# A change to a kernel

A Trainium2 kernel in raw Bass. Each change is traced through the code before it is run; then its result is given, and at the end why.

## The inputs

From the reference program:

~~~python
kernel_name = 'mk_xattn_seq_d1_seqx_r2_3ba68d'
~~~

The reference program's inputs, by name, type and shape:

~~~text
x: float32 [2, 2048, 512]
ctx_1024: float32 [2, 154, 512]
mask_BxS2_ik0: int32 [2, 154]
L0_xattn_ln0_w: float32 [512]
L0_xattn_ln0_b: float32 [512]
L0_xattn_qkv_w: float32 [1536, 512]
L0_xattn_sa_proj_w: float32 [512, 512]
L0_xattn_ln1_w: float32 [512]
L0_xattn_ln1_b: float32 [512]
L0_xattn_q_w: float32 [512, 512]
L0_xattn_k_w: float32 [512, 512]
L0_xattn_v_w: float32 [512, 512]
L0_xattn_ca_proj_w: float32 [512, 512]
L0_xattn_ln2_w: float32 [512]
L0_xattn_ln2_b: float32 [512]
L0_xattn_fc1_w: float32 [2048, 512]
L0_xattn_fc1_b: float32 [2048]
L0_xattn_fc2_w: float32 [512, 2048]
L0_xattn_fc2_b: float32 [512]
~~~

## The kernel

This version passes the check below. Parts that the changes do not touch are left out, as marked.

~~~python
import math
from contextlib import ExitStack
import concourse.bass as bass
from concourse import mybir
P = 128
ALU = mybir.AluOpType
ACT = mybir.ActivationFunctionType
F32 = mybir.dt.float32
F32R = mybir.dt.float32r
I32 = mybir.dt.int32
AX_X = mybir.AxisListType.X
HEAD_DIM = 32
HEADS_PER_GROUP = P // HEAD_DIM
TOK = 512
SUB = TOK // P
# ... lines 16 to 24 left out
    def sbuf(self, name, shape, dtype=F32):
        return self.stack.enter_context(self.nc.sbuf_tensor(f"{self.phase}_{name}", shape, dtype))
    def psum(self, name, shape):
        return self.stack.enter_context(self.nc.psum_tensor(f"{self.phase}_{name}", shape, F32))
    def sem(self, name):
        self.sems.append(self.nc.alloc_semaphore(f"{self.phase}_{name}"))
        return self.sems[-1]
# ... lines 32 to 435 left out
    second = first = 0
# ... lines 437 to 489 left out
def attention_phase(nc, name, q_t, k_t, v, out, keys, tiles_per_stage, mask_rows=None):
# ... lines 491 to 496 left out
    stages_per_group = tokens // batches // span
    groups = batches * groups_per_batch
    stages = groups * stages_per_group
    heads = HEADS_PER_GROUP
    scale = 1.0 / math.sqrt(HEAD_DIM)
    masked = mask_rows is not None
    base = 3 * HEAD_DIM
    score_rows = base + (2 if masked else 0)
    exp_rows = score_rows + 2
    long = keys >= TOK
    n_k = -(-keys // P)
# ... lines 508 to 518 left out
    ring = 3 if long else 2
    n_items = len(items)
    per_head = n_items // heads
# ... lines 522 to 524 left out
    p_slots = 8 if long else 4
# ... lines 526 to 530 left out
    n_sums = len(sum_ends)
# ... lines 532 to 546 left out
        at = 2 * sum_ends[p][1] + sum_lag
# ... lines 548 to 556 left out
    at = schedule.index(("first", n_parts - 1, 1))
# ... lines 558 to 564 left out
        at, (what, n, of) = schedule.index(after), job
# ... lines 566 to 573 left out
        last_sum = [job for job in schedule if job[0] == "add_up" and job[1] == (r + 1) * sums_per_tile - 1][0]
        of = last_sum[2]
# ... lines 576 to 589 left out
        what, number, of = job
# ... lines 591 to 600 left out
            if what == "second" and number == heads * (steps - n_k + tiles[-1]) + heads - 1:
                traffic.append((n, "k", j, of))
            if what == "weigh" and number == steps - n_k + tiles[-1]:
# ... lines 604 to 606 left out
    with ExitStack() as stack:
        m = Memory(nc, stack, name)
        k_move = m.sbuf("k_move", [P, heads, keys], F32R)
        k_hold = m.sbuf("k_hold", [P, heads, keys], F32R)
        q_hold = m.sbuf("q_hold", [P, heads, span], F32R)
        q_move = m.sbuf("q_move", [P, 2, heads, span], F32R)
        v_sb = m.sbuf("v_sb", [P, n_k, P])
        expo = m.sbuf("expo", [P, p_slots, heads, TOK])
        pair_sum = m.sbuf("pair_sum", [P, pair_slots, heads, TOK])
# ... lines 616 to 619 left out
        max_high = m.sbuf("max_high", [n_max, P], F32R)
        max_low = m.sbuf("max_low", [n_max, P], F32R)
# ... lines 622 to 625 left out
        first = m.psum("first", [P, ring, TOK])
        second = m.psum("second", [P, ring, TOK])
# ... lines 628 to 632 left out
        k_move_loaded = [m.sem(f"k_move_loaded{h}") for h in range(len(head_sets))]
        k_hold_loaded = [m.sem(f"k_hold_loaded{j}") for j in range(len(sets))]
        v_loaded = [m.sem(f"v_loaded{j}") for j in range(len(sets))]
        q_hold_loaded = [m.sem(f"q_hold_loaded{h}") for h in range(len(head_sets))]
        q_move_loaded = m.sem("q_move_loaded")
        max_loaded = m.sem("max_loaded")
        first_done = m.sem("first_done")
        first_read = m.sem("first_read")
# ... lines 641 to 643 left out
        second_done = m.sem("second_done")
# ... lines 645 to 647 left out
        total_done = m.sem("total_done")
# ... lines 649 to 651 left out
        mean_done = m.sem("mean_done")
        out_stored = [m.sem(f"out_stored{u}") for u in range(2)]
        waits_passed = m.sem("waits_passed")
        def ge(eng, sem, value, alone=False):
            if isinstance(value, int) and value <= 0:
                return
            if alone and not isinstance(value, int):
                wait_alone(eng, sem, value, waits_passed)
            else:
                eng.wait_ge(sem, value)
        k_count = 16 * (3 + masked)
        n_constants = 2 + masked
        with nc.Block() as block:
            @block.sync
            def _(sp):
                def stacked(dst, src, parts, rows, cols, sem):
                    for j, part in enumerate(parts):
                        sp.dma_start(dst[j * HEAD_DIM:(j + 1) * HEAD_DIM].bitcast(F32),
                                     src[part, rows, cols].rearrange("(a d) t -> d a t", d=HEAD_DIM)).then_inc(sem, 16)
                def group_of(g):
                    return g // groups_per_batch, g % groups_per_batch
                def mask_of(b, n_heads, k0, n):
                    return mask_rows[b, :, k0:k0 + n].unsqueeze(1).to_broadcast([2, n_heads, n])
                def load_k_move(g, h):
                    b, group = group_of(g)
                    a, n = head_sets[h][0], len(head_sets[h])
                    stacked(k_move[:, a:a + n], k_t, (0, 0, 1), bass.ds(group * P + a * HEAD_DIM, n * HEAD_DIM),
                            bass.ds(b * keys, keys), k_move_loaded[h])
                    if masked:
                        sp.dma_start(k_move[base:base + 2, a:a + n].bitcast(F32), mask_of(b, n, 0, keys)).then_inc(
                            k_move_loaded[h], 16)
                def load_k_hold(g, j):
                    b, group = group_of(g)
                    k0, n = sets[j][0] * width, len(sets[j]) * width
                    stacked(k_hold[:, :, k0:k0 + n], k_t, (0, 0, 1), bass.ds(group * P, P),
                            bass.ds(b * keys + k0, n), k_hold_loaded[j])
                    if masked:
                        sp.dma_start(k_hold[base:base + 2, :, k0:k0 + n].bitcast(F32), mask_of(b, heads, k0, n)).then_inc(
                            k_hold_loaded[j], 16)
# ... lines 691 to 696 left out
                def query_slice(i, r=0, n=span):
                    b, group = group_of(i // stages_per_group)
                    return group, bass.ds(b * (tokens // batches) + (i % stages_per_group) * span + r * TOK, n)
                def load_q_hold(i, h):
                    group, cols = query_slice(i)
                    a, n = head_sets[h][0], len(head_sets[h])
                    stacked(q_hold[:, a:a + n], q_t, (0, 1, 0), bass.ds(group * P + a * HEAD_DIM, n * HEAD_DIM), cols,
                            q_hold_loaded[h])
                def load_q_move(i):
                    group, cols = query_slice(i)
                    stacked(q_move[:, i % 2], q_t, (0, 1, 0), bass.ds(group * P, P), cols, q_move_loaded)
                def load_max(i):
                    ge(sp, first_read, n_reads * (i + 1), alone=True)
                    for row, src in ((score_rows, max_high), (score_rows + 1, max_low)):
                        sp.dma_start(q_move[row:row + 1, i % 2].rearrange("o a (s t) -> o (a s) t", t=P).bitcast(F32),
                                     src[:].bitcast(F32)).then_inc(max_loaded, 16)
                def store_out(i, r):
                    n = i * r_tiles + r
                    ge(sp, mean_done, n + 1, alone=True)
                    group, cols = query_slice(i, r, TOK)
                    sp.dma_start(out[bass.ds(group * P, P), cols], mean[:, r % n_acc]).then_inc(out_stored[r % n_acc], 16)
                def stage(i, g, qt):
# ... lines 719 to 721 left out
                    new_next = (qt + 1) % stages_per_group == 0 and not last
                    new_after = (qt + 2) % stages_per_group == 0 and not last2
                    after = (i + 2) // stages_per_group if isinstance(i, int) or stages_per_group == 1 else g + 1
# ... lines 725 to 754 left out
                for h in range(len(head_sets)):
# ... lines 756 to 758 left out
                    sp.wait_ge(first_done, per_head * (head_sets[h][-1] + 1))
# ... lines 760 to 775 left out
                for u in range(n_acc):
                    sp.wait_ge(out_stored[u], 16 * stages * r_tiles // n_acc)
            @block.gpsimd
            def _(pool):
                make_identity(nc, pool, identity, ident_done)
                pool.wait_ge(ident_done, 2)
                nc.gpsimd.memset(k_hold[base:base + 4].bitcast(F32), -1.0).then_inc(second_constants, 1)
                for u in range(2):
                    pool.wait_ge(second_constants, u + 1)
                    nc.gpsimd.memset(q_move[base:base + 4, u].bitcast(F32), 1.0).then_inc(second_constants, 1)
                pool.wait_ge(second_constants, 3)
                def add_pairs(i):
                    for n, (what, p) in enumerate(pool_ops):
                        if what == "pair":
# ... lines 790 to 794 left out
                            nc.gpsimd.tensor_tensor(pair_sum[0:width, p % pair_slots], expo[0:width, t % p_slots],
                                                    expo[0:width, (t + 1) % p_slots], ALU.add).then_inc(pool_done, 1)
                        else:
                            a, b = sum_ends[p]
                            ge(pool, pool_done, len(pool_ops) * i + n)
                            nc.gpsimd.tensor_tensor(pair_sum[0:width, a % pair_slots], pair_sum[0:width, a % pair_slots],
                                                    pair_sum[0:width, b % pair_slots], ALU.add).then_inc(pool_done, 1)
# ... lines 802 to 805 left out
            def _(pe):
                def first_pass(i, part):
                    n, half = part // parts, part % parts
                    a, s, k0 = items[n]
# ... lines 810 to 824 left out
                    if half == parts - 1:
                        mm.then_inc(first_done, 1)
                def turn_max(i):
                    ge(pe, row_max_done, i + 1)
                    nc.tensor.transpose(first[0:n_turned, 0, 0:P], row_max[:], identity[:]).then_inc(turned, 1)
                def second_pass(i, n):
                    t, a = n // heads, n % heads
                    r, k = t // n_k, t % n_k
                    if a == 0 and r == 0:
                        for j, tiles in enumerate(sets):
                            if k == tiles[0]:
                                ge(pe, k_hold_loaded[j], k_count * (i // stages_per_group + 1))
                    if n == 0:
                        ge(pe, q_move_loaded, 48 * (i + 1))
                        ge(pe, max_loaded, 32 * (i + 1))
                    held = n - ring if n >= ring else (heads * steps - 1 - n) // ring * ring + n - heads * steps
                    ge(pe, exp_done, heads * steps * i + held + 1)
                    nc.tensor.matmul(second[0:width, n % ring], k_hold[0:exp_rows, a, k * width:(k + 1) * width],
                                     q_move[0:exp_rows, i % 2, a, r * TOK:(r + 1) * TOK],
                                     start=True, stop=True).then_inc(second_done, 1)
                def weigh(i, t):
                    r, k = t // n_k, t % n_k
                    if r == 0:
                        for j, tiles in enumerate(sets):
                            if k == tiles[0]:
                                ge(pe, v_loaded[j], 16 * (i // stages_per_group + 1))
                    if k == 0:
                        ge(pe, weighted_read, i * r_tiles + r - n_acc + 1)
                    ge(pe, exp_done, heads * (steps * i + t) + heads)
                    for a in range(heads):
                        cols = slice(a * HEAD_DIM, (a + 1) * HEAD_DIM)
                        mm = nc.tensor.matmul(weighted[cols, r % n_acc], v_sb[0:width, k, cols],
                                              expo[0:width, t % p_slots, a], start=k == 0, stop=k == n_k - 1)
                    mm.then_inc(weighted_done, 1)
                def add_up(i, p):
                    r, k = p // sums_per_tile, p % sums_per_tile
                    a, b = sum_ends[p]
                    op = pool_ops.index(("sum", p) if b > a else ("pair", a))
                    slot = a % pair_slots
                    if k == 0:
                        ge(pe, sums_read, i * r_tiles + r - n_acc + 1)
                    ge(pe, pool_done, len(pool_ops) * i + op + 1)
                    for a in range(heads):
                        cols = slice(a * HEAD_DIM, (a + 1) * HEAD_DIM)
                        mm = nc.tensor.matmul(total[cols, r % n_acc], ones[0:width], pair_sum[0:width, slot, a],
                                              start=k == 0, stop=k == sums_per_tile - 1)
                    mm.then_inc(total_done, 1)
# ... lines 872 to 938 left out
            def _(dve):
                if masked:
                    nc.vector.memset(q_hold[base:base + 2].bitcast(F32), 1.0).then_inc(first_constants, 1)
# ... lines 942 to 944 left out
                def maxima(i, n):
                    a, s, k0 = items[n]
                    ge(dve, first_done, n_items * i + n + 1)
                    if long:
# ... lines 949 to 951 left out
                        nc.vector.tensor_reduce(part_max[:, a * r_tiles * SUB + s, k:k + 1], first[:, n % ring],
                                                AX_X, ALU.max).then_inc(first_read, 1)
                    else:
                        if n == 0:
                            ge(dve, turned, i)
                        at = a * r_tiles * SUB + s
                        nc.vector.tensor_reduce(
                            row_max[:, at:at + 2], first[:, n % ring, 0:2 * keys].rearrange("p (s k) -> p s k", k=keys),
                            AX_X, ALU.max).then_inc(first_read if n < n_items - 1 else row_max_done, 1)
                def split_max(i):
# ... lines 962 to 967 left out
                    nc.vector.tensor_copy(max_high[:], first[0:n_max, 0, 0:P]).then_inc(max_high_done, 1)
                    ge(dve, max_high_done, i + 1)
                    nc.vector.tensor_tensor(max_low[:], first[0:n_max, 0, 0:P], max_high[:].bitcast(F32),
                                            ALU.subtract).then_inc(first_read, 1 if long else 2)
                def divide(i, r, part):
                    n = i * r_tiles + r
                    if part < 2:
                        ge(dve, sums_read, n + 1)
                        ge(dve, mean_done, n)
                        cols = slice(part * (TOK // 2), (part + 1) * (TOK // 2))
                        nc.vector.reciprocal(inverse[:, cols], sums[:, cols]).then_inc(inverse_done, 1)
                    else:
# ... lines 980 to 983 left out
                        nc.vector.tensor_tensor(mean[:, u], unscaled[:], inverse[:], ALU.mult).then_inc(mean_done, 1)
# ... lines 985 to 999 left out
                for n in range(n_items):
# ... lines 1001 to 1003 left out
                with dve.Fori(1, stages - 1) as i:
                    stage(i, True, True)
                stage(stages - 1, True, False)
                for what, n, _ in tail:
                    if what == "divide":
                        for part in range(3):
                            divide(stages - 1, n, part)
def self_phase(nc, name, q_t, k_t, v, out, batches):
    tokens, features = q_t.shape[2], q_t.shape[1]
    keys = tokens // batches
    heads = HEADS_PER_GROUP
    groups_per_batch = features // P
    stages_per_group = keys // TOK
    groups = batches * groups_per_batch
    stages = groups * stages_per_group
    scale = 1.0 / math.sqrt(HEAD_DIM)
    base = 3 * HEAD_DIM
    exp_rows = base + 2
    n_k = keys // P
    n_items = heads * SUB * (keys // TOK)
    per_head = n_items // heads
# ... lines 1025 to 1032 stand in the diff
    ring = 3
# ... lines 1034 to 1043 stand in the diff
    def reads_until(i, n):
        if n < turn_after:
            return n_reads * i + n + (1 if isinstance(i, int) and i == 0 else 0)
        return n_reads * i + n + 1
    def reads_until_turned(i):
        if isinstance(i, int) and i == stages - 1:
            return n_reads * (i + 1)
        return n_reads * (i + 1) + turn_after
    def slot_free(i, slot, before):
        earlier = [n for n in range(before) if in_ring[n] == slot]
        turn = slot == turn_slot and before > turn_after
        if not earlier or (turn and earlier[-1] < turn_after):
            if turn:
                return reads_until_turned(i - 1) if not (isinstance(i, int) and i == 0) else 0
            if isinstance(i, int) and i == 0:
                return 0
            return reads_until(i - 1, [n for n in range(n_items) if in_ring[n] == slot][-1])
        return reads_until(i, earlier[-1])
    first_of = [[] for _ in range(blocks)]
    for n in range(n_items):
        at = n + ahead
# ... lines 1065 to 1074 stand in the diff
        half_sum = m.sbuf("half_sum", [P, 2, heads, TOK])
        ones = m.sbuf("ones", [P, HEAD_DIM])
        identity = m.sbuf("identity", [P, P])
        part_max = m.sbuf("part_max", [P, n_max, keys // TOK])
        row_max = m.sbuf("row_max", [P, n_max])
        max_high = m.sbuf("max_high", [n_max, P], F32R)
        max_low = m.sbuf("max_low", [n_max, P], F32R)
        unscaled = m.sbuf("unscaled", [P, TOK])
        mean = m.sbuf("mean", [P, TOK])
        first = m.psum("first", [P, ring, TOK])
        second = m.psum("second", [P, ring, TOK])
        weighted = m.psum("weighted", [P, TOK])
        total = m.psum("total", [P, TOK])
# ... lines 1088 to 1098 stand in the diff
        row_max_done = m.sem("row_max_done")
        turned = m.sem("turned")
        max_high_done = m.sem("max_high_done")
        second_done = m.sem("second_done")
        exp_done = m.sem("exp_done")
        pair_done = m.sem("pair_done")
        half_added = [m.sem(f"half_added{u}") for u in range(2)]
        weighted_done = m.sem("weighted_done")
        total_done = m.sem("total_done")
        weighted_read = m.sem("weighted_read")
        inverse_done = m.sem("inverse_done")
        mean_done = m.sem("mean_done")
        out_stored = m.sem("out_stored")
        waits_passed = m.sem("waits_passed")
        def ge(eng, sem, value, alone=False):
            if isinstance(value, int) and value <= 0:
                return
            if alone and not isinstance(value, int):
                wait_alone(eng, sem, value, waits_passed)
            else:
                eng.wait_ge(sem, value)
        with nc.Block() as block:
            @block.sync
            def _(sp):
                def stacked(dst, src, parts, rows, cols, sem):
                    for j, part in enumerate(parts):
                        sp.dma_start(dst[j * HEAD_DIM:(j + 1) * HEAD_DIM].bitcast(F32),
# ... lines 1126 to 1292 stand in the diff
                    for a in range(heads):
                        cols = slice(a * HEAD_DIM, (a + 1) * HEAD_DIM)
                        mm = nc.tensor.matmul(weighted[cols], v_sb[:, t, cols], expo[:, t % p_slots, a],
                                              start=t == 0, stop=t == n_k - 1)
                    mm.then_inc(weighted_done, 1)
# ... lines 1298 to 1344 stand in the diff
                    t, a = n // heads, n % heads
# ... lines 1346 to 1367 stand in the diff
                nc.vector.memset(ones[:], 1.0).then_inc(ones_done, 1)
                def maxima(i, n):
                    a, s, k0 = items[n]
                    ge(dve, first_done, n_items * i + n + 1)
                    if n == 0:
                        ge(dve, row_max_done, i)
                    k = k0 // TOK
                    nc.vector.tensor_reduce(part_max[:, a * SUB + s, k:k + 1], first[:, in_ring[n]], AX_X,
                                            ALU.max).then_inc(first_read, 1)
                    if n == n_items - 1:
                        ge(dve, first_read, reads_until(i, n))
                        ge(dve, turned, i)
                        nc.vector.tensor_reduce(row_max[:], part_max[:], AX_X, ALU.max).then_inc(row_max_done, 1)
                def split_max(i):
                    ge(dve, max_loaded, 32 * i)
                    ge(dve, turned, i + 1)
                    nc.vector.tensor_copy(max_high[:], first[0:n_max, turn_slot, 0:P]).then_inc(max_high_done, 1)
                    ge(dve, max_high_done, i + 1)
                    nc.vector.tensor_tensor(max_low[:], first[0:n_max, turn_slot, 0:P], max_high[:].bitcast(F32),
                                            ALU.subtract).then_inc(first_read, 1)
                def invert(i, part):
                    if part == 0:
                        ge(dve, total_done, n_sums * (i + 1))
                    cols = slice(part * (TOK // pieces), (part + 1) * (TOK // pieces))
                    nc.vector.reciprocal(total[:, cols], total[:, cols]).then_inc(inverse_done, 1)
                def divide(i):
                    ge(dve, inverse_done, pieces * (i + 1))
                    ge(dve, weighted_read, i + 1)
                    ge(dve, out_stored, 16 * i)
                    nc.vector.tensor_tensor(mean[:], total[:], unscaled[:], ALU.mult).then_inc(mean_done, 1)
                def period(i, with_last, with_next, with_after):
                    for j in range(blocks):
                        for at in range(per_block):
                            of, n = first_of[j][at]
                            if with_next if of == 1 else with_after:
# ... lines 1403 to 1411 stand in the diff
                for n in range(turn_after):
                    maxima(1, n)
                split_max(0)
                for n in range(turn_after, ahead):
                    maxima(1, n)
                period(0, False, True, True)
                with dve.Fori(1, stages - 2) as i:
                    period(i, True, True, True)
                period(stages - 2, True, True, False)
                period(stages - 1, True, False, False)
                for part in range(pieces):
                    invert(stages - 1, part)
                divide(stages - 1)
def context_phase(nc, ctx_t, mask, k_w, v_w, k_t, v, mask_rows):
    dim, keys = ctx_t.shape
    batches, batch_keys = mask.shape
    chunks = dim // P
    pieces = next(n for n in range(-(-keys // P), keys) if keys % n == 0)
    piece = keys // pieces
    assert keys <= TOK
    with ExitStack() as stack:
# ... lines 1433 to 1436 left out
        c_raw = m.sbuf("c_raw", [P, chunks, keys])
# ... lines 1438 to 1457 left out
        with nc.Block() as block:
            @block.sync
            def _(sp):
# ... lines 1461 to 1465 left out
                for part, src in ((0, bias_high), (1, bias_low)):
                    sp.dma_start(mask_rows[:, part], src[:].bitcast(F32)).then_inc(stored, 16)
                for g in range(chunks):
                    sp.wait_ge(result_ready, g + 1)
                    for part, src in ((0, k_high), (1, k_low)):
                        sp.dma_start(k_t[part, g * P:(g + 1) * P, :], src[:, g].bitcast(F32)).then_inc(stored, 16)
# ... lines 1472 to 1474 left out
                sp.wait_ge(stored, 16 * (2 + 2 * chunks + pieces))
            @block.scalar
            def _(act):
# ... lines 1478 to 1482 left out
                for g in range(chunks):
                    act.wait_ge(product_done, g + 1)
                    nc.scalar.activation(k_high[:, g], result[:, g, 0:keys], ACT.Copy).then_inc(k_high_done, 1)
            @block.vector
            def _(dve):
# ... lines 1488 to 1494 left out
                nc.vector.tensor_scalar(bias[:], mask_raw[:], -1.0, 1.0, ALU.mult, ALU.add).then_inc(bias_done, 1)
# ... lines 1496 to 1510 left out
            def _(pe):
                pe.wait_ge(split_done, 2)
                for g in range(chunks):
                    for c in range(chunks):
                        cols = slice(g * P, (g + 1) * P)
# ... lines 1516 to 1519 left out
                for n in range(pieces):
                    for c in range(chunks):
                        cols = slice(n * piece, (n + 1) * piece)
# ... lines 1523 to 1525 left out
def mlp_phase(nc, x_in, xn, w1, b1, w2, b2, out):
# ... lines 1527 to 1533 left out
    ring = 4
    slots = 2
    with ExitStack() as stack:
# ... lines 1537 to 1578 left out
        with nc.Block() as block:
            @block.sync
            def _(sp):
                x_view = x_in.rearrange("(t s p) d -> t p s d", p=P, s=SUB)
                out_view = out.rearrange("(t s p) d -> t p s d", p=P, s=SUB)
                def load_norm(t, u):
                    for part, to in ((0, xt_high), (1, xt_low)):
                        sp.dma_start(to[:, u].bitcast(F32), xn[part].rearrange("(c p) t -> p c t", p=P)[
                            :, :, bass.ds(t * TOK, TOK)]).then_inc(xn_loaded[u], 16)
                def load_x(t, u):
                    sp.dma_start(x[:, u], x_view[t]).then_inc(x_loaded[u], 16)
                def load_set(k):
# ... lines 1591 to 1593 left out
                    if k % 2 == 0:
                        src = w1.rearrange("(c p) n -> p c n", p=P)[:, :, j * per_set * P:(j + 1) * per_set * P]
                    else:
                        src = w2.rearrange("(k p) n -> p k n", p=P)[:, j * per_set:(j + 1) * per_set]
                    sp.dma_start(raw[:, k % 2], src).then_inc(w_loaded[k % 2], 16)
# ... lines 1599 to 1620 left out
            def _(pe):
                def first_product(t, u, j):
# ... lines 1623 to 1626 left out
                    if not (isinstance(t, int) and t == 0 and j < ring):
                        pe.wait_ge(gelu_done, steps * t + j - ring + 1)
                    cols = slice(j % per_set * P, (j % per_set + 1) * P)
# ... lines 1630 to 1634 left out
                def second_product(t, j):
# ... lines 1636 to 1638 left out
                    for s in range(SUB):
                        if j == 0 and not (isinstance(t, int) and t == 0):
                            pe.wait_ge(out_done, SUB * (t - 1) + s + 1)
                        cols = slice(s * P, (s + 1) * P)
# ... lines 1643 to 1657 left out
            def _(act):
# ... lines 1659 to 1664 left out
                def split_high(k):
                    act.wait_ge(w_loaded[k % 2], 16 * (k // 2 + 1))
                    to = w1_high if k % 2 == 0 else w2_high
                    nc.scalar.activation(to[:, k // 2], raw[:, k % 2], ACT.Copy).then_inc(w_high_done, 1)
# ... lines 1669 to 1678 left out
            def _(dve):
# ... lines 1680 to 1687 left out
                def add_bias(t, u):
                    dve.wait_ge(x_loaded[u], 16 * (t // 2 + 1))
                    for s in range(SUB):
                        nc.vector.tensor_tensor(x[:, u, s], x[:, u, s], b2_row[:], ALU.add).then_inc(bias_added, 1)
# ... lines 1692 to 1715 left out
def transformer_block(nc, x, ctx_t, mask, ln0_w, ln0_b, wq, wk, wv, sa_w, ln1_w, ln1_b, cq_w, ck_w, cv_w, ca_w,
# ... lines 1717 to 1721 left out
    q_t = scratch("q_t", [2, dim, tokens])
    k_t = scratch("k_t", [2, dim, tokens])
# ... lines 1724 to 1774 left out
~~~

## The check

Each version is built for the chip and then run in the instruction-level simulator with its race detector on. The run must end, and the outputs must be finite and agree with the reference within bounds. A version can fail by a data race, a semaphore race, a deadlock, NaN or inf, wrong values, a read of memory that it has not written, or a refusal by the build. The simulator fills memory that was never written with NaN and refuses most reads of bytes that still belong to an earlier tile. The race detector takes semaphore waits and drains, with what follows from them, as order. Queue order serves between TensorE's matmuls and transposes, except in the row-tile case below; on another engine it does not order a compute instruction's write after an earlier compute instruction's read, whatever the distance. It also counts as data races, when nothing orders them, two engines on one PSUM bank and 32-partition quadrant, reads included; two matmuls from different row tiles of one tiling mode into one bank and quadrant; and two Pool instructions in which different Q7 cores both read or both write the same 16 partitions, the cores being counted from each operand's start partition. A wait on an engine's compute instruction covers its earlier compute instructions. Most reads of SBUF or PSUM bytes last written under another tensor's name are refused, padding included.

## Change 1, to the kernel above

~~~diff
--- before.py
+++ after.py
@@ -1025,8 +1025,8 @@
     n_max = heads * SUB
     n_reads = n_items + 1
     n_seconds = heads * n_k
-    blocks = n_k
-    per_block = heads
+    blocks = n_k // 2
+    per_block = 2 * heads
     firsts_per_block = n_items // blocks
     ahead = per_head
     turn_after = 2
@@ -1034,10 +1034,13 @@
     p_slots = 8
     pieces = 4
     k_set = n_k // 4
+    q_slots = 4
+    round_stages = 2 * stages_per_group
+    rounds = stages // round_stages
     n_pairs = n_k // 2
     n_sums = 2
-    adds_per_stage = n_pairs // 2 - 1
-    sums_after = {4: [(-1, 0), (-1, 1)]}
+    n_adds = n_pairs + 1
+    late_sum, early_sum, invert_from, max_sent = 2, 7, 3, 6
     items = [(a, s, k0) for a in range(heads) for s in range(SUB) for k0 in range(0, keys, TOK)]
     in_ring = [0, 1] + [(n + turn_after) % ring for n in range(turn_after, n_items)]
     turn_slot = turn_after % ring
@@ -1065,10 +1068,8 @@
         first_of[n // firsts_per_block].append((1, at) if at < n_items else (2, at - n_items))
     with ExitStack() as stack:
         m = Memory(nc, stack, name)
-        k_move = m.sbuf("k_move", [P, heads, keys], F32R)
-        k_hold = m.sbuf("k_hold", [P, heads, keys], F32R)
-        q_hold = m.sbuf("q_hold", [P, heads, TOK], F32R)
-        q_move = m.sbuf("q_move", [P, 2, heads, TOK], F32R)
+        k = m.sbuf("k", [P, 2, heads, keys], F32R)
+        q = m.sbuf("q", [P, q_slots, heads, TOK], F32R)
         v_sb = m.sbuf("v_sb", [P, n_k, P])
         expo = m.sbuf("expo", [P, p_slots, heads, TOK])
         pair_sum = m.sbuf("pair_sum", [P, 2, heads, TOK])
@@ -1088,11 +1089,10 @@
         ident_done = m.sem("ident_done")
         ones_done = m.sem("ones_done")
         rows_set = m.sem("rows_set")
-        k_move_loaded = [m.sem(f"k_move_loaded{a}") for a in range(heads)]
-        k_hold_loaded = [m.sem(f"k_hold_loaded{j}") for j in range(4)]
+        k_loaded = [m.sem(f"k_loaded{a}") for a in range(heads)]
         v_loaded = [m.sem(f"v_loaded{j}") for j in range(4)]
-        q_hold_loaded = [m.sem(f"q_hold_loaded{a}") for a in range(heads)]
-        q_move_loaded = m.sem("q_move_loaded")
+        q_first_loaded = [m.sem(f"q_first_loaded{a}") for a in range(heads)]
+        q_loaded = [m.sem(f"q_loaded{u}") for u in range(2)]
         max_loaded = m.sem("max_loaded")
         first_done = m.sem("first_done")
         first_read = m.sem("first_read")
@@ -1126,167 +1126,149 @@
                                      src[part, rows, cols].rearrange("(a d) t -> d a t", d=HEAD_DIM)).then_inc(sem, 16)
                 def group_of(g):
                     return g // groups_per_batch, g % groups_per_batch
-                def load_k_move(g, a):
+                def load_k(g, u, a):
                     b, group = group_of(g)
-                    stacked(k_move[:, a:a + 1], k_t, (0, 0, 1), bass.ds(group * P + a * HEAD_DIM, HEAD_DIM),
-                            bass.ds(b * keys, keys), k_move_loaded[a])
-                def load_k_hold(g, j):
-                    b, group = group_of(g)
-                    k0, n = j * k_set * P, k_set * P
-                    stacked(k_hold[:, :, k0:k0 + n], k_t, (0, 0, 1), bass.ds(group * P, P), bass.ds(b * keys + k0, n),
-                            k_hold_loaded[j])
+                    stacked(k[:, u, a:a + 1], k_t, (0, 0, 1), bass.ds(group * P + a * HEAD_DIM, HEAD_DIM),
+                            bass.ds(b * keys, keys), k_loaded[a])
                 def load_v(g, j):
                     b, group = group_of(g)
                     k0 = j * k_set
                     sp.dma_start(v_sb[:, k0:k0 + k_set],
                                  v[bass.ds(b * keys + k0 * P, k_set * P), bass.ds(group * P, P)]
                                  .rearrange("(k p) d -> p k d", p=P)).then_inc(v_loaded[j], 16)
-                def query_slice(i):
-                    b, group = group_of(i // stages_per_group)
-                    return group, bass.ds(b * keys + (i % stages_per_group) * TOK, TOK)
-                def load_q_hold(i, a):
-                    group, cols = query_slice(i)
-                    stacked(q_hold[:, a:a + 1], q_t, (0, 1, 0), bass.ds(group * P + a * HEAD_DIM, HEAD_DIM), cols,
-                            q_hold_loaded[a])
-                def load_q_move(i):
-                    group, cols = query_slice(i)
-                    stacked(q_move[:, i % 2], q_t, (0, 1, 0), bass.ds(group * P, P), cols, q_move_loaded)
-                def load_max(i):
-                    ge(sp, first_read, reads_until_turned(i), alone=True)
-                    for row, src in ((base, max_high), (base + 1, max_low)):
-                        sp.dma_start(q_move[row:row + 1, i % 2].rearrange("o a (s t) -> o (a s) t", t=P).bitcast(F32),
-                                     src[:].bitcast(F32)).then_inc(max_loaded, 16)
-                def store_out(i):
-                    ge(sp, mean_done, i + 1, alone=True)
-                    group, cols = query_slice(i)
+                def query_slice(r, c):
+                    b, group = group_of(2 * r + c // stages_per_group)
+                    return group, bass.ds(b * keys + c % stages_per_group * TOK, TOK)
+                def load_q(r, c):
+                    group, cols = query_slice(r, c)
+                    stacked(q[:, c % q_slots], q_t, (0, 1, 0), bass.ds(group * P, P), cols, q_loaded[c % 2])
+                def load_first_q(a):
+                    stacked(q[:, 0, a:a + 1], q_t, (0, 1, 0), bass.ds(a * HEAD_DIM, HEAD_DIM), bass.ds(0, TOK),
+                            q_first_loaded[a])
+                def store_out(r, c):
+                    ge(sp, mean_done, round_stages * r + c + 1, alone=True)
+                    group, cols = query_slice(r, c)
                     sp.dma_start(out[bass.ds(group * P, P), cols], mean[:]).then_inc(out_stored, 16)
-                def period(i, g, qt):
+                def period(r, c):
+                    i = round_stages * r + c
                     number = i if isinstance(i, int) else None
-                    has_next = number is None or number < stages - 1
-                    has_after = number is None or number < stages - 2
-                    new_next = (qt + 1) % stages_per_group == 0 and has_next
-                    new_after = (qt + 2) % stages_per_group == 0 and has_after
-                    after = (i + 2) // stages_per_group if number is not None else g + 1
-                    def heads_free(a):
-                        if has_after:
-                            ge(sp, first_done, n_items * (i + 1) + per_head * (a + 1), alone=True)
-                            load_q_hold(i + 2, a)
-                            if new_after:
-                                load_k_move(after, a)
-                    def k_free(j):
-                        if new_next:
-                            ge(sp, second_done, n_seconds * i + heads * k_set * (j + 1), alone=True)
-                            load_k_hold(g + 1, j)
+                    g, qt = 2 * r + c // stages_per_group, c % stages_per_group
+                    last_group = number is not None and number >= stages - stages_per_group
                     def v_free(j):
-                        if new_next:
+                        if qt == stages_per_group - 1 and not last_group:
                             ge(sp, weighted_done, n_k * i + k_set * (j + 1), alone=True)
                             load_v(g + 1, j)
-                    if has_next:
+                    if number is None or number < stages - 3:
                         ge(sp, second_done, n_seconds * i, alone=True)
-                        ge(sp, q_move_loaded, 48 * (i + 1), alone=True)
-                        load_q_move(i + 1)
-                    heads_free(0)
+                        ge(sp, q_loaded[(c + 1) % 2], 48 * (round_stages // 2 * r + (c + 2) // 2), alone=True)
+                        load_q(r, c + 3)
+                    if qt == 0 and not last_group:
+                        for a in range(heads):
+                            load_k(g + 1, (c // stages_per_group + 1) % 2, a)
                     if qt == 0 and number != 0:
                         ge(sp, weighted_done, n_k * i, alone=True)
                         load_v(g, 3)
-                    k_free(0)
-                    heads_free(1)
                     v_free(0)
                     if number != 0:
-                        store_out(i - 1)
-                    k_free(1)
-                    heads_free(2)
+                        store_out(r, c - 1)
                     v_free(1)
-                    k_free(2)
-                    heads_free(3)
-                    if has_next:
-                        load_max(i + 1)
                     v_free(2)
-                    k_free(3)
                 for a in range(heads):
-                    load_q_hold(0, a)
-                    load_k_move(0, a)
-                load_q_move(0)
-                sp.wait_ge(rows_set, 1)
+                    load_first_q(a)
+                    load_k(0, 0, a)
+                load_q(0, 1)
+                load_q(0, 2)
                 for j in range(4):
-                    load_k_hold(0, j)
                     load_v(0, j)
-                for a in range(heads):
-                    sp.wait_ge(first_done, per_head * (a + 1))
-                    load_q_hold(1, a)
-                sp.wait_ge(rows_set, 3)
-                load_max(0)
-                for qt in range(stages_per_group):
-                    period(qt, 0, qt)
-                with sp.Fori(1, groups - 1) as g:
-                    for qt in range(stages_per_group):
-                        period(g * stages_per_group + qt, g, qt)
-                for qt in range(stages_per_group):
-                    period((groups - 1) * stages_per_group + qt, groups - 1, qt)
-                store_out(stages - 1)
+                period(0, 0)
+                with sp.Fori(0, rounds - 1) as r:
+                    for c in range(1, round_stages + 1):
+                        period(r, c)
+                for c in range(1, round_stages):
+                    period(rounds - 1, c)
+                store_out(rounds - 1, round_stages - 1)
                 sp.wait_ge(out_stored, 16 * stages)
             @block.gpsimd
             def _(pool):
                 make_identity(nc, pool, identity, ident_done)
                 pool.wait_ge(ident_done, 2)
-                nc.gpsimd.memset(k_hold[base:base + 2].bitcast(F32), -1.0).then_inc(rows_set, 1)
                 for u in range(2):
-                    pool.wait_ge(rows_set, u + 1)
-                    nc.gpsimd.memset(q_move[base:base + 2, u].bitcast(F32), 0.0).then_inc(rows_set, 1)
-                pool.wait_ge(rows_set, 3)
-                def add_pair(i, p):
-                    u, t = p % 2, 2 * p
+                    ge(pool, rows_set, u)
+                    nc.gpsimd.memset(k[base:base + 2, u].bitcast(F32), -1.0).then_inc(rows_set, 1)
+                pool.wait_ge(rows_set, 2)
+                def add_pair(i, p, to):
+                    t = 2 * p
                     ge(pool, exp_done, n_seconds * i + heads * (t + 2))
-                    if 2 <= p < 4:
-                        ge(pool, total_done, n_sums * i)
-                        to = half_sum[:, u]
-                    else:
-                        ge(pool, half_added[u], 16 * (adds_per_stage * i + max(p // 2 - 1, 0)))
-                        to = pair_sum[:, u]
                     nc.gpsimd.tensor_tensor(to, expo[:, t % p_slots], expo[:, (t + 1) % p_slots], ALU.add).then_inc(
                         pair_done, 1)
-                def add_half(i, p):
-                    u = p % 2
-                    ge(pool, pair_done, n_pairs * i + p + 1, alone=True)
+                def add_half(i, p, u, part):
+                    ge(pool, pair_done, n_adds * i + p + 1, alone=True)
                     pool.dma_start(half_sum[:, u].rearrange("p a t -> p (a t)"),
-                                   pair_sum[:, u].rearrange("p a t -> p (a t)"), accum_op=ALU.add).then_inc(
+                                   pair_sum[:, part].rearrange("p a t -> p (a t)"), accum_op=ALU.add).then_inc(
                         half_added[u], 16)
                 def add_pairs(i):
-                    for p in range(n_pairs):
-                        add_pair(i, p)
-                        if p >= 2:
-                            add_half(i, p)
+                    ge(pool, total_done, n_sums * i - 1)
+                    add_pair(i, 0, half_sum[:, 0])
+                    ge(pool, total_done, n_sums * i)
+                    add_pair(i, 1, half_sum[:, 1])
+                    ge(pool, half_added[1], 48 * i)
+                    add_pair(i, 2, pair_sum[:, 0])
+                    add_half(i, 2, 0, 0)
+                    ge(pool, pair_done, n_adds * i)
+                    add_pair(i, 3, pair_sum[:, 1])
+                    add_half(i, 3, 1, 1)
+                    ge(pool, half_added[0], 32 * i + 16)
+                    add_pair(i, 4, pair_sum[:, 0])
+                    add_half(i, 4, 0, 0)
+                    ge(pool, half_added[1], 48 * i + 16)
+                    add_pair(i, 5, pair_sum[:, 1])
+                    add_half(i, 5, 1, 1)
+                    ge(pool, half_added[0], 32 * i + 32)
+                    add_pair(i, 6, pair_sum[:, 0])
+                    ge(pool, half_added[1], 48 * i + 32, alone=True)
+                    add_half(i, 6, 1, 0)
+                    add_pair(i, 7, pair_sum[:, 1])
+                    ge(pool, half_added[1], 48 * i + 48)
+                    ge(pool, pair_done, n_adds * i + n_pairs)
+                    nc.gpsimd.tensor_tensor(half_sum[:, 1], half_sum[:, 1], pair_sum[:, 1], ALU.add).then_inc(
+                        pair_done, 1)
                 add_pairs(0)
                 with pool.Fori(1, stages) as i:
                     add_pairs(i)
             @block.tensor
             def _(pe):
-                def first_pass(i, n):
+                def first_pass(r, c, n):
+                    i = round_stages * r + c
                     a, s, k0 = items[n]
                     if n % per_head == 0:
-                        ge(pe, q_hold_loaded[a], 48 * (i + 1))
-                        ge(pe, k_move_loaded[a], 48 * (i // stages_per_group + 1))
+                        if isinstance(i, int) and i == 0:
+                            pe.wait_ge(q_first_loaded[a], 48)
+                        elif a == 0:
+                            ge(pe, q_loaded[c % 2], 48 * (round_stages // 2 * r + (c + 1) // 2))
+                        if c % stages_per_group == 0:
+                            ge(pe, k_loaded[a], 48 * (2 * r + c // stages_per_group + 1))
                     ge(pe, first_read, slot_free(i, in_ring[n], n))
-                    nc.tensor.matmul(first[:, in_ring[n]], q_hold[0:base, a, s * P:(s + 1) * P],
-                                     k_move[0:base, a, k0:k0 + TOK], start=True, stop=True).then_inc(first_done, 1)
+                    nc.tensor.matmul(first[:, in_ring[n]], q[0:base, c % q_slots, a, s * P:(s + 1) * P],
+                                     k[0:base, c // stages_per_group % 2, a, k0:k0 + TOK],
+                                     start=True, stop=True).then_inc(first_done, 1)
                 def turn_max(i):
                     ge(pe, first_read, slot_free(i + 1, turn_slot, turn_after))
                     ge(pe, row_max_done, i + 1)
                     nc.tensor.transpose(first[0:n_max, turn_slot, 0:P], row_max[:], identity[:]).then_inc(turned, 1)
-                def second_pass(i, n):
+                def second_pass(r, c, n):
+                    i = round_stages * r + c
                     t, a = n // heads, n % heads
-                    if a == 0 and t % k_set == 0:
-                        ge(pe, k_hold_loaded[t // k_set], 48 * (i // stages_per_group + 1))
                     if n == 0:
-                        ge(pe, q_move_loaded, 48 * (i + 1))
                         ge(pe, max_loaded, 32 * (i + 1))
                     held = n - ring if n >= ring else (n_seconds - 1 - n) // ring * ring + n - n_seconds
                     ge(pe, exp_done, n_seconds * i + held + 1)
-                    nc.tensor.matmul(second[:, n % ring], k_hold[0:exp_rows, a, t * P:(t + 1) * P],
-                                     q_move[0:exp_rows, i % 2, a], start=True, stop=True).then_inc(second_done, 1)
-                def weigh(i, t):
-                    if t % k_set == 0:
-                        ge(pe, v_loaded[t // k_set], 16 * (i // stages_per_group + 1))
+                    nc.tensor.matmul(second[:, n % ring],
+                                     k[0:exp_rows, c // stages_per_group % 2, a, t * P:(t + 1) * P],
+                                     q[0:exp_rows, c % q_slots, a], start=True, stop=True).then_inc(second_done, 1)
+                def weigh(r, c, t):
+                    i = round_stages * r + c
+                    if t % k_set == 0 and c % stages_per_group == 0:
+                        ge(pe, v_loaded[t // k_set], 16 * (2 * r + c // stages_per_group + 1))
                     if t == 0:
                         ge(pe, weighted_read, i)
                     ge(pe, exp_done, n_seconds * i + heads * (t + 1))
@@ -1298,47 +1280,53 @@
                 def add_up(i, n):
                     if n == 0:
                         ge(pe, mean_done, i)
-                    ge(pe, half_added[n], 16 * adds_per_stage * (i + 1))
+                        ge(pe, half_added[0], 32 * (i + 1))
+                    else:
+                        ge(pe, pair_done, n_adds * (i + 1))
                     for a in range(heads):
                         cols = slice(a * HEAD_DIM, (a + 1) * HEAD_DIM)
                         mm = nc.tensor.matmul(total[cols], ones[:], half_sum[:, n, a],
                                               start=n == 0, stop=n == n_sums - 1)
                     mm.then_inc(total_done, 1)
-                def batch(i, j, with_last, with_this):
-                    if j > 0 and with_this:
-                        weigh(i, j - 1)
-                    if j == 0 and with_last:
-                        weigh(i - 1, n_k - 1)
-                    for of, n in sums_after.get(j, ()):
-                        if with_this if of == 0 else with_last:
-                            add_up(i + of, n)
-                def period(i, with_last, with_next, with_after):
+                tiles_of = n_k // blocks
+                def batch(r, c, j, with_last, with_this):
+                    for t in range(tiles_of * (j - 1), tiles_of * j):
+                        if t >= 0 and with_this:
+                            weigh(r, c, t)
+                        if t < 0 and with_last:
+                            weigh(r, c - 1, t + n_k)
+                    if j == late_sum and with_last:
+                        add_up(round_stages * r + c - 1, 1)
+                    if j == early_sum and with_this:
+                        add_up(round_stages * r + c, 0)
+                def period(r, c, with_last, with_next, with_after):
                     for j in range(blocks):
                         for at in range(per_block):
                             of, n = first_of[j][at]
                             if with_next if of == 1 else with_after:
-                                first_pass(i + of, n)
+                                first_pass(r, c + of, n)
                             if of == 2 and n == turn_after - 1 and with_next:
-                                turn_max(i + 1)
-                            second_pass(i, j * per_block + at)
-                        batch(i, j, with_last, True)
+                                turn_max(round_stages * r + c + 1)
+                            second_pass(r, c, j * per_block + at)
+                        batch(r, c, j, with_last, True)
                 pe.wait_ge(ident_done, 2)
                 pe.wait_ge(ones_done, 1)
                 for n in range(n_items):
-                    first_pass(0, n)
+                    first_pass(0, 0, n)
                 for n in range(turn_after):
-                    first_pass(1, n)
+                    first_pass(0, 1, n)
                 turn_max(0)
                 for n in range(turn_after, ahead):
-                    first_pass(1, n)
-                pe.wait_ge(rows_set, 3)
-                period(0, False, True, True)
-                with pe.Fori(1, stages - 2) as i:
-                    period(i, True, True, True)
-                period(stages - 2, True, True, False)
-                period(stages - 1, True, False, False)
-                for j in range(5):
-                    batch(stages, j, True, False)
+                    first_pass(0, 1, n)
+                pe.wait_ge(rows_set, 2)
+                period(0, 0, False, True, True)
+                with pe.Fori(0, rounds - 1) as r:
+                    for c in range(1, round_stages + 1):
+                        period(r, c, True, True, True)
+                for c in range(1, round_stages):
+                    period(rounds - 1, c, True, c < round_stages - 1, c < round_stages - 2)
+                for j in range(late_sum + 1):
+                    batch(rounds - 1, round_stages, j, True, False)
             @block.scalar
             def _(act):
                 def exponential(i, n):
@@ -1346,22 +1334,35 @@
                     if a == 0:
                         ge(act, weighted_done, n_k * i + t - p_slots + 1)
                         if t % 2 == 0:
-                            ge(act, pair_done, n_pairs * i + (t - p_slots) // 2 + 1)
+                            p = (t - p_slots) // 2
+                            ge(act, pair_done, n_adds * i + p + 1 if p >= 0 else n_adds * (i - 1) + p + n_pairs + 1)
                     ge(act, second_done, n_seconds * i + n + 1)
                     nc.scalar.activation(expo[:, t % p_slots, a], second[:, n % ring], ACT.Exp, scale=scale).then_inc(
                         exp_done, 1)
+                def load_max(r, c):
+                    ge(act, first_read, reads_until_turned(round_stages * r + c), alone=True)
+                    for row, src in ((base, max_high), (base + 1, max_low)):
+                        act.dma_start(q[row:row + 1, c % q_slots].rearrange("o a (s t) -> o (a s) t", t=P).bitcast(F32),
+                                      src[:].bitcast(F32)).then_inc(max_loaded, 16)
                 def take_weighted(i):
                     ge(act, weighted_done, n_k * (i + 1))
                     ge(act, mean_done, i)
                     nc.scalar.activation(unscaled[:], weighted[:], ACT.Copy).then_inc(weighted_read, 1)
-                def period(i, with_last):
+                def period(r, c, with_last, with_next):
+                    i = round_stages * r + c
                     for n in range(n_seconds):
                         exponential(i, n)
                         if n == per_block + 1 and with_last:
                             take_weighted(i - 1)
-                period(0, False)
-                with act.Fori(1, stages) as i:
-                    period(i, True)
+                        if n == (max_sent + 1) * per_block - 1 and with_next:
+                            load_max(r, c + 1)
+                load_max(0, 0)
+                period(0, 0, False, True)
+                with act.Fori(0, rounds - 1) as r:
+                    for c in range(1, round_stages + 1):
+                        period(r, c, True, True)
+                for c in range(1, round_stages):
+                    period(rounds - 1, c, True, c < round_stages - 1)
                 take_weighted(stages - 1)
             @block.vector
             def _(dve):
@@ -1403,9 +1404,9 @@
                                 maxima(i + of, n)
                             if of == 2 and n == turn_after - 1 and with_next:
                                 split_max(i + 1)
-                            if with_last and 5 <= j < 5 + pieces and at == 1:
-                                invert(i - 1, j - 5)
-                            if with_last and j == 5 + pieces and at == 1:
+                            if with_last and invert_from <= j < invert_from + pieces and at == 1:
+                                invert(i - 1, j - invert_from)
+                            if with_last and j == invert_from + pieces and at == 1:
                                 divide(i - 1)
                 for n in range(n_items):
                     maxima(0, n)
~~~

### Trace

1. Diff in order.
   - Constants: `blocks = n_k // 2`, `per_block = 2 * heads`, `q_slots = 4`, `round_stages`, `rounds`, `n_adds = n_pairs + 1`, and block numbers for sums, inverts and maxima.
   - Buffers: `k` with two slots and `q` with four replace `k_move`, `k_hold`, `q_hold`, `q_move`.
   - Semaphores: `k_loaded[a]`, `q_first_loaded[a]`, `q_loaded[2]`.
   - SP: new loads and a new `period(r, c)`; `load_max` leaves SP.
   - Pool: memsets of `k` rows 96 and 97 only; a written-out `add_pairs` with an extra add on Pool.
   - PE: new operands, waits and batching.
   - ACT: new pair counts, and `load_max` issued from ACT.
   - DVE: inverts at blocks 3 to 6, divide at block 7.

2. Sizes. `add_pairs` names pairs 0 to 7, so n_k = 16, keys = 2048, stages_per_group = 4, round_stages = 8, n_items = n_seconds = 64, blocks = 8 and ahead = 16. Bytes per partition: `k` 65536, `q` 32768, `v_sb` 8192, `expo` 65536, `pair_sum` 16384, `half_sum` 16384, `unscaled` and `mean` 4096, small tiles 128+512+256+64+512+512 = 1984. The sum is 210880. The Trainium skill's SBUF page gives about 208 KiB usable, 212992, so it fits. PSUM holds 3+3+1+1 = 8 banks as before.

3. Who writes the rows that matmuls read? `k` rows 0 to 95 come from `load_k`, and rows 96 and 97 of both slots from the memset, behind `pe.wait_ge(rows_set, 2)`. `q` rows 96 and 97 come from `load_max`, which fills 4×512 elements per row from [16, 128], behind `max_loaded, 32 * (i + 1)`. The removed zero memset is therefore not needed. The local `k = k0 // TOK` lives only in `maxima`, so the new closure name is not shadowed where it is used.

4. `load_max` on ACT. Does the wait for the split hang? It sits after exponential 55. `turn_max(i + 1)` is issued at block 6, position 1, before second 49, so PE passed it earlier. DVE's earlier inverts need `total_done` from batch 2. Count: `reads_until_turned(0)` = 65 + 2 = 67 = 64 + 2 + one split. Slot reuse: stage i-4's second passes finished before ACT reached stage i-1. No cycle.

5. Pool counts at stage i. `half_sum[:,0]` takes pairs 0, 2, 4; `half_sum[:,1]` takes 1, 3, 5, 6, 7. Pair 0 waits `total_done` 2i-1, which is `add_up(i-1, 0)` at batch 7; pair 1 waits 2i. Pair 2 reuses `pair_sum[:,0]` after 48i. Pair 3 reuses slot 1 after `pair_done` 9i, the previous final add. Pairs 4, 5, 6 follow 32i+16, 48i+16, 32i+32. `add_half(i, 6, 1, 0)` and pair 7 follow 48i+32. The final add follows 48i+48 and 9i+8. Each accumulating DMA on one half lands before the next is issued. These hold.

6. ACT's reuse of `expo`. At t = 0, p = -4, and the wait is 9(i-1)+5, pair 4 of the previous stage, which reads tiles 8 and 9 and so slots 0 and 1. At t = 6 it is 9(i-1)+8. At t = 8 it is 9i+1. `weighted_done` 16i + t - 7 is served by batch j-3. PE at block 2 needs nothing of Pool beyond pair 6 of the previous stage, so `add_up(i-1, 1)` at batch 2 does not close a cycle.

7. `q` counts. Stage 1 needs `q_loaded[1]` at 48, stage 2 `q_loaded[0]` at 48, stage 3 `q_loaded[1]` at 96; `48 * (4r + (c + 1) // 2)` gives those, and 4r+4 at c = 8. Before `load_q(r, c + 3)` SP waits `q_loaded[(c + 1) % 2]` for stage c+1, the preceding user of that semaphore. Slot (c-1)%4 is free because of `second_done, 64 * i`. This semaphore never has two loads in flight.

8. `k` counts. Is the same care taken for `k_loaded[a]`? At a middle trip, i = 4g, SP has waited `second_done` 256g. Stage 4g's first passes up to item 63 were issued by block 5 of stage 4g-1, so PE had already passed `k_loaded[a]` at 48(g+1). The next increments then come after that wait.

9. First trip. SP issues `load_k(0, 0, a)` for each head, three DMAs of 16 each on `k_loaded[a]`, then `load_q(0, 1)`, `load_q(0, 2)`, the four `load_v`, then `period(0, 0)`. There `ge(sp, second_done, 0)` is dropped by `value <= 0`. The next wait is `q_loaded[1]` ≥ 48, stage 1's query alone. After `load_q(0, 3)`, qt == 0 and number 0 lead to `load_k(g + 1, 1, a)`: three more DMAs on the same `k_loaded[a]`. `number != 0` removes the weighted wait. No line on SP waits for `k_loaded` or `first_done`.

10. Consumer: `ge(pe, k_loaded[a], 48 * (2 * r + c // stages_per_group + 1))` is 48 for stage 0. Up to 96 can now be arriving from six DMAs, so 48 can be met by engine increments of group 1 while part of group 0 is still in flight. Could the wait on `q_loaded[1]` order them, being for later DMAs on the same queue? The Trainium skill's DMA page says completion is not FIFO per issuing engine, and that two DMAs in flight sharing one semaphore let a wait pass early. So it does not. The destination slots differ, which leaves the writes themselves disjoint; the ambiguity is in the semaphore. The removed `heads_free` held the earlier order, by `first_done` before each `load_k_move`.

11. Remaining places. `load_v(g + 1, j)` waits `weighted_done`. `store_out(r, c - 1)` waits `mean_done`, and divide waits `out_stored`. Tail batches 0 to 2 weigh tiles 14 and 15 and run the late sum. The two DMAs of a stage on `max_loaded` are ordered after the previous stage's two by the split's wait on 32i.

12. Weighing. The sums, slots and schedules close. What is left is the first reload of `k`, on every schedule: group 1's increments on `k_loaded[a]` are not ordered with PE's wait for 48. The same gap leaves stage 0's read of `k` slot 0 unproven, but the semaphore fault stands first. The forecast is a semaphore race on `k_loaded`; doubt remains only over whether the detector takes the later query wait as covering earlier DMAs.

Verdict before the run: it fails with a semaphore race (chance of passing: 21 in 100).

### Result

The version passed the check. It also gave the right result on a Trainium2 chip.

## Why change 1 passed

A near version failed with a semaphore race:

~~~text
SemaphoreRace: PE (I-3381) waits for semaphore $115 self_q_loaded >= 48, which can be met by SP (I-2544) (incremented it to 16), SP (I-2545) (incremented it to 32), SP (I-2546) (incremented it to 48) and also by SP (I-2544) (incremented it to 16), SP (I-2545) (incremented it to 32), SP (I-2546) (incremented it to 48), SP (I-2547) (incremented it to 64), SP (I-2548) (incremented it to 80), SP (I-2549) (incremented it to 96), SP (I-2557) (incremented it to 144): on hardware the wait may pass after either.
~~~

From that version to this one:

~~~diff
--- before.py
+++ after.py
@@ -1093,5 +1093,5 @@
         v_loaded = [m.sem(f"v_loaded{j}") for j in range(4)]
         q_first_loaded = [m.sem(f"q_first_loaded{a}") for a in range(heads)]
-        q_loaded = m.sem("q_loaded")
+        q_loaded = [m.sem(f"q_loaded{u}") for u in range(2)]
         max_loaded = m.sem("max_loaded")
         first_done = m.sem("first_done")
@@ -1142,5 +1142,5 @@
                 def load_q(r, c):
                     group, cols = query_slice(r, c)
-                    stacked(q[:, c % q_slots], q_t, (0, 1, 0), bass.ds(group * P, P), cols, q_loaded)
+                    stacked(q[:, c % q_slots], q_t, (0, 1, 0), bass.ds(group * P, P), cols, q_loaded[c % 2])
                 def load_first_q(a):
                     stacked(q[:, 0, a:a + 1], q_t, (0, 1, 0), bass.ds(a * HEAD_DIM, HEAD_DIM), bass.ds(0, TOK),
@@ -1161,5 +1161,5 @@
                     if number is None or number < stages - 3:
                         ge(sp, second_done, n_seconds * i, alone=True)
-                        ge(sp, q_loaded, 48 * (i + 2), alone=True)
+                        ge(sp, q_loaded[(c + 1) % 2], 48 * (round_stages // 2 * r + (c + 2) // 2), alone=True)
                         load_q(r, c + 3)
                     if qt == 0 and not last_group:
@@ -1245,5 +1245,5 @@
                             pe.wait_ge(q_first_loaded[a], 48)
                         elif a == 0:
-                            ge(pe, q_loaded, 48 * i)
+                            ge(pe, q_loaded[c % 2], 48 * (round_stages // 2 * r + (c + 1) // 2))
                         if c % stages_per_group == 0:
                             ge(pe, k_loaded[a], 48 * (2 * r + c // stages_per_group + 1))
~~~

The riskiest point is the early reload of `k`. In `period(0, 0)`, `load_k(g + 1, 1, a)` adds to the same `k_loaded[a]` that PE awaits at 48. Before it, SP runs `ge(sp, q_loaded[(c + 1) % 2], 48 * (round_stages // 2 * r + (c + 2) // 2), alone=True)`, here `q_loaded[1]` at 48. That is stage 1's query, from `load_q(0, 1)`, issued on SP after every `load_k(0, 0, a)`. The later full count on the same queue decides: it covers the earlier loads, so group 0's 48 is complete before group 1 adds. The DMA page supports this on the chip: both loads have 32 as slowest dimension, hence 16 engines each, and an increment lands only after that engine's earlier writes.

The near version had one `q_loaded`. `load_q(0, 1)` and `load_q(0, 2)` are issued with no wait between them, so PE's 48 could be met by I-2544 to I-2546 or with help from I-2547 to I-2549 (likely those two loads; I-2557 likely belongs to `load_q(0, 3)`). With `q_loaded[c % 2]`, stages 1 and 2 use different semaphores, and stage 3's load follows the wait for stage 1's 48.

The trace in hindsight. Step 10 went wrong: "So it does not." It took "completion is not FIFO per issuing engine" as a general denial. The page's example is a later DMA on one engine after an earlier one on 16. The shapes were not checked: `load_k` and `load_q` both have 32 partitions outermost, on both sides through `d=HEAD_DIM`, so each uses all 16 engines and the later full count covers the earlier loads. For the same reason the step's earlier sentence is false, that 48 "can be met by engine increments of group 1 while part of group 0 is still in flight". Step 9 had already found the protecting wait, `q_loaded[1]` ≥ 48, correctly.

Step 12 inherits the error, including its claim that stage 0's read of `k` slot 0 is unproven; the passing version has no such fault. Step 7 is right and closes the near version's race. The sums in steps 2, 4, 5, 6 and 8 recount correctly: 210880 bytes, 67 reads, nine pair increments a stage.

To carry over. When one semaphore takes a second DMA load, look for what orders it after the consumer's wait or after the first load's increments. The latter can be a wait by the issuer between the two loads, on the first load itself or on a DMA that the same engine issued after it; in the second case check that both DMAs use all 16 engines. Two loads issued back to back on one semaphore have no such wait.
